# A change to a kernel

A Trainium2 kernel in raw Bass for eight cores. Each change is traced through the code before it is run; then its result is given, and at the end why.

## The inputs

The reference program's inputs, by name, type and shape, before any split over the cores:

~~~text
x: float32 [8, 1024, 128]
adj: int32 [1024, 1024]
L0_gnn_Wq: float32 [128, 128]
L0_gnn_bq: float32 [128]
L0_gnn_Wk: float32 [128, 128]
L0_gnn_bk: float32 [128]
L0_gnn_Wv: float32 [128, 128]
L0_gnn_bv: float32 [128]
L0_gnn_Wo: float32 [128, 128]
L0_gnn_bo: float32 [128]
L0_gnn_gamma: float32 [128]
L0_gnn_beta: float32 [128]
L1_gnn_W: float32 [128, 128]
L1_gnn_a: float32 [256, 1]
L2_gnn_wq: float32 [128, 128]
L2_gnn_bq: float32 [128]
L2_gnn_wk: float32 [128, 128]
L2_gnn_bk: float32 [128]
L2_gnn_wv: float32 [128, 128]
L2_gnn_bv: float32 [128]
L2_gnn_wo: float32 [128, 128]
L2_gnn_bo: float32 [128]
L3_gnn_W: float32 [8, 128, 16]
L3_gnn_a_src: float32 [8, 16]
L3_gnn_a_dst: float32 [8, 16]
L3_gnn_beta_tilde: float32 []
L3_gnn_W_out: float32 [128, 128]
~~~

## The kernel

This version passes the check below. Parts that the changes do not touch are left out, as marked.

~~~python
from contextlib import ExitStack
import numpy as np
import concourse.bass as bass
from concourse import mybir
F32 = mybir.dt.float32
F32R = mybir.dt.float32r
BF16 = mybir.dt.bfloat16
I32 = mybir.dt.int32
ACT = mybir.ActivationFunctionType
ALU = mybir.AluOpType
AX = mybir.AxisListType
P = 128
B, N, D = 8, 1024, 128
T = N // P
HALF = 512
NH = N // HALF
H0, DH0 = 4, 32
H3, DH3 = 8, 16
SLOT3 = 32
SCALE = 1.0 / float(np.sqrt(DH0))
E_HI, E_LO = float(np.exp(10.0)), float(np.exp(-10.0))
BIG = 1e38
FLOOR = -1e30
ALPHA = 0.2
PRIOR_EPS = 1e-6
LN_EPS = 1e-5
EXP_AND_LN = 6
RING = 6
UNITS0 = 2 * NH * T
CHUNKS0 = NH * T
CAPPED = range(7, 28, 4)
O0_AT = 24
PREPARE_AT = 1
MASK_AHEAD = 3
EDGES_AT = 4
EDGES_EARLY = 3
UNITS2 = T * H0
EARLY_HEADS = 1
WARM = 4
COPY_LAG, T_LAG, VALUES_LAG = 2, 1, 1
PT_RING = 8
CHUNKS3 = H3 * T // 4
O3_LAG = 2
REFILL = 3
SHARED = (3, 5, 9, 12)
FACTORS_SPREAD = (2, 3, 0, 1, 6, 7, 4, 5)
FACTORS_KEPT = (3, 2, 6, 7)
def by_gpsimd(n):
    return (2, 3) if n in SHARED else (3,)
POOL_ORDER = [(n, k) for n in range(CHUNKS3) for k in by_gpsimd(n)]
VECTOR_ORDER = [(0, 2), (1, 2), (0, 0), (0, 1), (1, 0), (1, 1)]
VECTOR_ORDER += [(n, k) for n in range(2, T - 2) for k in range(4) if k not in by_gpsimd(n)]
VECTOR_ORDER += [(n, k) for k in range(4) for n in range(T - 2, T) if k not in by_gpsimd(n)]
VECTOR_ORDER += [(n, k) for n in range(T, CHUNKS3) for k in range(4) if k not in by_gpsimd(n)]
def tiles_until(order, n):
    return 1 + max(at for at, (m, _) in enumerate(order) if m <= n)
WQ, WK, WV, WO = 0, 1, 2, 3
WOUT3 = 8
MATRICES = ["L0_gnn_Wq", "L0_gnn_Wk", "L0_gnn_Wv", "L0_gnn_Wo", "L2_gnn_wq", "L2_gnn_wk", "L2_gnn_wv",
            "L2_gnn_wo", "L3_gnn_W_out"]
COLS = ["L0_gnn_bq", "L0_gnn_bk", "L2_gnn_bq", "L2_gnn_bk"]
ROWS = ["L0_gnn_bv", "L0_gnn_bo", "L0_gnn_gamma", "L0_gnn_beta", "L2_gnn_bv", "L2_gnn_bo",
        "L1_gnn_a", "L3_gnn_a_src", "L3_gnn_a_dst"]
SQUARE = len(MATRICES)
BV0, BO0, GAMMA, BETA, BV2, BO2, A1, _, A3_SRC, A3_DST = range(10)
SIGNALS = (
    "x_in weights0_in weights_in rows_in x_stored "
    "consts biased "
    "mask0_ready edge_relu amax_t cap_ready mask1_ready "
    "amax_tr amax_row amax_b adjf "
    "beta_e beta_ready wa_ready "
    "g_ready edge_ready maskN_ready v3_zero "
    "dve_link act_link pool_link "
    "k_psum q_psum k_hi q_hi k_split q_split stack_psum k_stacked q_stacked "
    "var_ready isd_ready h_ready hT_psum hT_ready v_psum v_ready "
# ... lines 76 to 79 left out
    "d3_psum s3_psum v3_psum dmax3_ready s3_shifted r3_ready sums3_read dmaxb3_psum dm3_ready c3_ready nc3_ready "
    "r3_psum fac3_ready v3_ready "
    "p3_ready t3_ready p3_pool pv3_done o3_ready on3_psum on3_read cn3_ready cT3_psum cT3_ready o3_psum x_done")
class Links:
    def __init__(self, eng, sem):
        self.eng, self.sem, self.n = eng, sem, 0
    def __call__(self, ins):
        self.n += 1
        ins.then_inc(self.sem, 1)
        self.eng.wait_ge(self.sem, self.n)
def blocks(ap):
    return ap.rearrange("p (t d) -> p t d", d=P)
def spread(ap, n):
    return ap.unsqueeze(2).broadcast_to((ap.shape[0], ap.shape[1], n))
def repeat(ap, n):
    return ap.unsqueeze(1).broadcast_to((ap.shape[0], n, ap.shape[1]))
def build(nc, a, out):
    with ExitStack() as ctx:
        def sb(name, shape, dt=F32):
            return ctx.enter_context(nc.sbuf_tensor(name, shape, dt))
        def sem(name):
            return ctx.enter_context(nc.semaphore(name))
# ... lines 102 to 110 left out
        rows = sb("rows", [P, A3_DST + 1, P])
        wa1 = sb("wa1", [P, 2])
        ident = sb("ident", [P, P])
        ones = sb("ones", [P, P])
        beta3 = sb("beta3", [P, 4])
        identB = sb("identB", [P, P], BF16)
        onesB = sb("onesB", [P, 1], BF16)
        largest = sb("largest", [P, T])
        pick_k = sb("pick_k", [P, H0, 5, DH0], F32R)
        pick_q = sb("pick_q", [P, H0, 6, DH0], F32R)
        amax = sb("amax", [P, 8])
        xin = sb("xin", [P, N])
        xs = sb("xs", [P, N])
        hn = sb("hn", [P, N])
        hT = sb("hT", [P, N])
        vn = sb("vn", [P, N])
        ring = sb("ring", [P, RING, N])
        pair = sb("pair", [P, 2, N])
        tA, tB, tC = (sb(n, [P, N]) for n in ("tA", "tB", "tC"))
        pT = [tA[:], tC[:], xin[:], pair[:, 0, :], pair[:, 1, :], tB[:], hn[:], hT[:]]
        mask_free = maskB[:].rearrange("p t n -> p (t n)").bitcast(F32)
        fac3 = {3: pair[:, 0, :], 7: pair[:, 1, :], 6: xin[:], 2: mask_free[:, 0:N]}
        empty_row = mask_free[0:1, N:2 * N]
        scratch = pair[:, 1, :]
        cn3 = hn[:]
        v3 = sb("v3", [P, T, H3, SLOT3])
        bnst = sb("bnst", [P, T, 6])
        mv = sb("mv", [P, T, 2])
        veps, lnv, isd, nwt, rstd = (sb(n, [P, T]) for n in ("veps", "lnv", "isd", "nwt", "rstd"))
        dmax1 = sb("dmax1", [P, 2])
        small1 = sb("small1", [P, 4, T])
        small2 = sb("small2", [P, 3, UNITS2])
        dm1, c1, d1, rz1 = (small1[:, i, :] for i in range(4))
        v1 = pair[:].rearrange("p a (t c) -> p (a t) c", c=256)
        tiles1 = [ring[:, i, :] for i in range(RING)] + [xin[:], vn[:]]
        nm2, z2, rz2 = (small2[:, i, :] for i in range(3))
        adj_stage = v3[:].rearrange("p t h f -> p (t h f)").rearrange("p (s n) -> p s n", s=2)
        dmax3 = sb("dmax3", [P, 2])
        diag3 = sb("diag3", [P, H3])
        hsum = sb("hsum", [P, NH])
        dmaxb3 = sb("dmaxb3", [P, H3])
        sv3 = vn[:, 0:H3 * SLOT3]
        dm3, c3, d3, nc3, rz3 = (vn[:, HALF // 2 + i * T * H3:HALF // 2 + (i + 1) * T * H3] for i in range(5))
        dm3, c3, d3, nc3 = (t.rearrange("p (t h) -> p t h", h=H3) for t in (dm3, c3, d3, nc3))
        rz3 = rz3.rearrange("p (g w) -> p g w", g=2)
        with (nc.sbuf_tensor("parts", [P, 4, N], F32R) as parts,
              nc.sbuf_tensor("stacks", [P, 2 * H0, N], F32R) as stacks):
            k_parts, q_parts = parts[:, 0:2, :], parts[:, 2:4, :]
            ks, qs = stacks[:, 0:H0, :], stacks[:, H0:2 * H0, :]
        tiles3 = sb("tiles3", [P, 4 + 2 * H0, N])
        ring3 = [ring[:, i, :] for i in range(RING)] + [hT[:], tC[:]] + [tiles3[:, i, :] for i in range(4)]
        pool_ring3 = [tiles3[:, 4 + i, :] for i in range(2 * H0)]
        psum = ctx.enter_context(nc.psum_tensor("psum", [P, 3, N], F32))
        acc = ctx.enter_context(nc.psum_tensor("acc", [P, NH, HALF], F32))
        def slot0(u):
            return (u if u < O0_AT else u + 1) % 3
        slot = [psum[:, i, :] for i in range(3)]
        def cap(u):
            return pair[:, 0, CAPPED.index(u) % 2 * HALF:(CAPPED.index(u) % 2 + 1) * HALF]
        def stack_at(k, i, h, of_q):
            if (k, i) == (0, 1):
                return acc[:, of_q, :]
            return slot[(2 + 2 * h + of_q) % 3][:, i * HALF:(i + 1) * HALF]
        def stacked(k, i, h):
            return (NH * k + i) * H0 + h + 1
        def tile3(n, k):
            if k in by_gpsimd(n):
                return pool_ring3[POOL_ORDER.index((n, k)) % len(pool_ring3)]
            return ring3[VECTOR_ORDER.index((n, k)) % len(ring3)]
        sums3 = [acc[:].rearrange("p i c -> p (i c)"), slot[2]]
        sums3_nat = [sums3[0], slot[1]]
        sums1 = [slot[2].rearrange("p (t c) -> p t c", c=256), acc[:].rearrange("p i (t c) -> p (i t) c", c=256)]
        hx = hn[:]
        rzs = tB[:].rearrange("p (r c) -> p r c", r=2)
        part0 = tC[:].rearrange("p (r c) -> p r c", r=2)
        ctx0 = xs
        S = {name: sem(name) for name in SIGNALS.split()}
        adjT_in = [sem(f"adjT_in{c}") for c in range(T)]
        adj_in = [sem(f"adj_in{i}") for i in range(2)]
        block = ctx.enter_context(nc.Block())
        @block.sync
        def _(sp):
            sp.dma_start(xin[:].rearrange("p (t d) -> p t d", d=D),
                         a["x"].rearrange("(t p) d -> p t d", p=P)).then_inc(S["x_in"], 16)
            sp.dma_start(wT[:, 0:4, :], a["matrices"][:, 0:4, :]).then_inc(S["weights0_in"], 16)
            with nc.allow_non_contiguous_dma("a few columns, once"):
                sp.dma_start(cols[:], a["columns"]).then_inc(S["weights0_in"], 16)
            for c in range(T):
                sp.dma_start(edge[:, c, :].bitcast(I32), a["adjT"][c * P:(c + 1) * P, :]).then_inc(adjT_in[c], 16)
                if c == 1:
                    sp.dma_start(rows[:].rearrange("p r c -> p (r c)"),
                                 a["rows"].broadcast_to((P, (A3_DST + 1) * P))).then_inc(S["rows_in"], 16)
# ... lines 203 to 219 left out
        def _(pool):
# ... lines 221 to 237 left out
            pool.tensor_tensor(blocks(hn[:]), blocks(hn[:]), repeat(rows[:, BO0, :], T), ALU.add)
            pool.tensor_tensor(blocks(xin[:]), blocks(xin[:]), repeat(rows[:, BETA, :], T),
                               ALU.add).then_inc(S["biased"], 1)
            def edge_mask(c):
                pool.wait_ge(S["edge_relu"], c + 1)
                pool.tensor_scalar(mask1[:, c, :], edge[:, c, :], 0.0, None, ALU.is_gt).then_inc(S["mask1_ready"], 1)
            def upper_bound(u):
                half, c = u // 2 // T, u // 2 % T
                if half == 0:
                    pool.wait_ge(S["mask0_ready"], c + 1)
                if CAPPED.index(u) >= 2:
                    pool.wait_ge(S["p0_ready"], CAPPED[CAPPED.index(u) - 2] + 1)
                pool.tensor_scalar(cap(u), maskB[:, c, half * HALF:(half + 1) * HALF], E_HI, E_LO, ALU.add,
                                   ALU.max).then_inc(S["cap_ready"], 1)
            for m in range(CHUNKS0):
                for u in (2 * m + 4, 2 * m + 5):
                    if u in CAPPED:
                        upper_bound(u)
                if m % T and m < CHUNKS0 - 1:
                    half = slice(m // T * HALF, (m // T + 1) * HALF)
                    pool.wait_ge(S["ctx0_read"], m + 1)
# ... lines 259 to 269 left out
            pool.wait_ge(S["maskN_ready"], T)
            pool.memset(v3[:], 0.0).then_inc(S["v3_zero"], 1)
            pool.wait_ge(S["h_ready"], 6)
            pool.tensor_tensor(blocks(xs[:]), blocks(xs[:]), repeat(rows[:, BO2, :], T),
# ... lines 274 to 276 left out
                pool.tensor_tensor(edge[:, c, :], edge[:, c, :], mask1[:, c, :], ALU.mult).then_inc(S["edge_ready"], 1)
            pool.wait_ge(S["edge_ready"], T)
            for n in range(CHUNKS3):
                for k in by_gpsimd(n):
                    tile = tile3(n, k)
                    pool.wait_ge(S["t3_ready"], POOL_ORDER.index((n, k)) + 1)
                    pool.tensor_tensor(tile, tile, edge[:, n % T, :], ALU.mult).then_inc(S["p3_pool"], 1)
        @block.tensor
        def _(pe):
            mm = nc.tensor.matmul
            def transpose_blocks(dst, src):
                for t in range(T):
                    last = nc.tensor.transpose(dst[:, t * P:(t + 1) * P], src[:, t * P:(t + 1) * P], ident[:])
                return last
            def transpose_half(dst, src, i):
                for t in range(i * T // 2, (i + 1) * T // 2):
                    last = nc.tensor.transpose(dst[:, t * P:(t + 1) * P], src[:, t * P:(t + 1) * P], ident[:])
                return last
            def keep_clock(dst, products):
                for _ in range(products):
                    mm(dst, ident[:], ident[:], start=True, stop=True)
            def h_transposed(layer, i, dst):
                pe.wait_ge(S["h_ready"], 2 * layer + i + 1)
                transpose_half(dst, hx, i).then_inc(S["hT_psum"], 1)
            def project_T(layer, dst, w, i):
                pe.wait_ge(S["hT_ready"], 2 * layer + i + 1)
                return mm(dst[:, i * HALF:(i + 1) * HALF], w, hT[:, i * HALF:(i + 1) * HALF],
                          start=True, stop=True)
            def project_rows(dst, lhs, w, i):
                for t in range(i * T // 2, (i + 1) * T // 2):
                    last = mm(dst[:, t * P:(t + 1) * P], lhs[:, t * P:(t + 1) * P], w, start=True, stop=True)
                return last
            def project_values(k):
                for i in range(2):
                    last = project_rows(acc[:].rearrange("p i c -> p (i c)"), hT, wT[:, 4 * k + WV, :], i)
                last.then_inc(S["v_psum"], 1)
            def stack_heads(k, i, heads=range(H0)):
                cs = slice(i * HALF, (i + 1) * HALF)
                for s in range(2 * heads[0], 2 * heads[-1] + 2):
# ... lines 316 to 319 left out
                    if s < 2:
                        pe.wait_ge(S["q_split" if of_q else "k_split"], NH * k + i + 1)
                    if (k, i) == (0, 1):
                        if h:
                            pe.wait_ge(S["q_stacked" if of_q else "k_stacked"], stacked(k, i, h - 1))
                    elif s >= 3:
                        pe.wait_ge(S["q_stacked" if (s - 3) % 2 else "k_stacked"], stacked(k, i, (s - 3) // 2))
                    dst = stack_at(k, i, h, of_q)
                    mm(dst, flat[:, shift * DH0:shift * DH0 + P], parts[:, 0, cs], start=True, stop=False)
                    mm(dst, flat[:, 0:P], parts[:, 1, cs], start=False, stop=True).then_inc(S["stack_psum"], 1)
            def queries_keys(k):
                for i in range(NH):
# ... lines 332 to 343 left out
            def layer0():
                def scores(u):
# ... lines 346 to 350 left out
                    elif u >= 3:
                        pe.wait_ge(S["e0_done"], u - 2 if u < O0_AT or u >= O0_AT + 3 else u - 1)
                    if u % 2 == 0 and half == 0:
                        pe.wait_ge(S["mask0_ready"], c + 1)
# ... lines 355 to 431 left out
            def layer2():
                def scores(w):
                    blk, h = w // H0, w % H0
                    if w >= 2:
                        pe.wait_ge(S["nm2_ready"], w - 1)
                    for i in range(NH):
                        cs = slice(i * HALF, (i + 1) * HALF)
                        last = mm(slot[1 - w % 2][:, cs], qs[:, h, blk * P:(blk + 1) * P], ks[:, h, cs],
                                  start=True, stop=True)
                    last.then_inc(S["s2_ready"], 1)
                def transposed(w):
                    pe.wait_ge(S["p2_ready"], w + 1)
                    for i, copied in enumerate(("t2_even", "t2_odd")):
                        if w:
                            pe.wait_ge(S[copied], w)
                        transpose_half(slot[2], ring[:, w % RING, :], i).then_inc(S["t2_psum"], 1)
                def values(blk, part):
# ... lines 449 to 452 left out
                    for c in range(part * T // H0, (part + 1) * T // H0):
                        for h in range(H0):
                            last = mm(acc[h * DH0:(h + 1) * DH0, blk // 4, blk % 4 * P:(blk % 4 + 1) * P],
                                      vn[:, c * P + h * DH0:c * P + (h + 1) * DH0],
                                      pT[(H0 * blk + h) % PT_RING][:, c * P:(c + 1) * P],
# ... lines 458 to 473 left out
                def degrees(i):
                    for c in range(T):
                        last = mm(slot[2][0:1, i * HALF:(i + 1) * HALF], onesB[:],
                                  mask1[:, c, i * HALF:(i + 1) * HALF], start=(c == 0), stop=(c == T - 1))
                    last.then_inc(S["degree_psum"], 1)
                for w in range(UNITS2, UNITS2 + VALUES_LAG + H0):
                    values((w - VALUES_LAG) // H0 - 1, (w - VALUES_LAG) % H0)
                    if w == UNITS2 + VALUES_LAG + 1:
                        pe.wait_ge(S["rz2_ready"], 1)
                        for i in range(2):
                            transpose_half(slot[0], tA, i).then_inc(S["rzT2_psum"], 1)
                for i in range(2):
                    pe.wait_ge(S["ctx2_ready"], i + 1)
                    project_rows(slot[1], tC, wT[:, 4 + WO, :], i).then_inc(S["o2_psum"], 1)
                degrees(0)
                degrees(1)
                keep_clock(acc[:, 0, 0:P], 10)
            def layer3():
                for i in range(NH):
# ... lines 493 to 499 left out
                for i in range(NH):
                    mm(acc[:, 1, 0:P], hsum[:, i:i + 1].broadcast_to((P, P)), w3[:, 0:P],
                       start=(i == 0), stop=(i == 1))
                for t in range(T):
                    if t == T // 2:
                        pe.wait_ge(S["dmax3_ready"], 1)
                        mm(acc[:, 0, 0:H3], ones[:], diag3[:], start=True, stop=True).then_inc(S["dmaxb3_psum"], 1)
                    last = mm(psum[:, t // 4, t % 4 * 256:t % 4 * 256 + P + H3], hT[:, t * P:(t + 1) * P], w3[:],
                              start=True, stop=True)
                last.then_inc(S["v3_psum"], 1)
                def row_factors(h, dst):
                    for i in range(NH):
                        cs = slice(i * HALF, (i + 1) * HALF)
                        if h == 2:
                            pe.wait_ge(S["r3_ready"], i + 1)
                        last = mm(dst[i], ident[:, h * DH3:h * DH3 + 1].broadcast_to((P, P)), tB[:, cs],
                                  start=True, stop=True)
                    last.then_inc(S["r3_psum"], 1)
                accs = [acc[:, i, :] for i in range(NH)]
                slots = [[slot[k][:, i * HALF:(i + 1) * HALF] for i in range(NH)] for k in range(3)]
                pe.wait_ge(S["sums3_read"], 1)
                row_factors(2, slots[2])
                row_factors(3, accs)
                pe.wait_ge(S["v3_ready"], 1)
                row_factors(0, slots[0])
                row_factors(1, slots[1])
                for n in range(CHUNKS3):
                    g, c = n // T, n % T
                    if n == T - REFILL:
                        for k in range(2):
                            pe.wait_ge(S["p3_ready"], VECTOR_ORDER.index((T - 1, k)) + 1)
                            row_factors(4 + k, slots[k])
                    if c == 0:
                        pe.wait_ge(S["fac3_ready"], 1 if g == 0 else 4)
                        for i in range(NH):
                            mm(sums3[g][:, i * HALF:(i + 1) * HALF], sv3[0:1, g * P:(g + 1) * P],
                               empty_row[:, i * HALF:(i + 1) * HALF], start=True, stop=False)
                    pe.wait_ge(S["p3_ready"], tiles_until(VECTOR_ORDER, n))
                    pe.wait_ge(S["p3_pool"], tiles_until(POOL_ORDER, n))
                    for i in range(NH):
                        for h in range(4):
                            last = mm(sums3[g][32 * h:32 * h + 32, i * HALF:(i + 1) * HALF], v3[:, c, 4 * g + h, :],
                                      tile3(n, h)[:, i * HALF:(i + 1) * HALF],
                                      start=False, stop=(c == T - 1))
                        if n == CHUNKS3 - 1 and i == 0:
                            last.then_inc(S["pv3_done"], 1)
                    last.then_inc(S["pv3_done"], 1)
                    if n in (1, 4):
                        pe.wait_ge(S["fac3_ready"], 2 if n == 1 else 3)
                        row_factors(6 if n == 1 else 7, slots[2])
                    if n == T + O3_LAG:
                        pe.wait_ge(S["o3_ready"], 1)
                        transpose_blocks(sums3_nat[0], tA).then_inc(S["on3_psum"], 1)
                for i in range(2):
                    pe.wait_ge(S["o3_ready"], i + 2)
                    transpose_half(sums3_nat[1], tC, i).then_inc(S["on3_psum"], 1)
                pe.wait_ge(S["on3_read"], 1)
                for i in range(2):
                    pe.wait_ge(S["cn3_ready"], i + 1)
                    transpose_half(sums3[0], cn3, i).then_inc(S["cT3_psum"], 1)
                for i in range(2):
                    pe.wait_ge(S["cT3_ready"], i + 1)
                    project_rows(slot[0], tA, wT[:, WOUT3, :], i).then_inc(S["o3_psum"], 1)
            pe.wait_ge(S["consts"], 1)
            keep_clock(slot[0][:, 0:P], 8)
            queries_keys(0)
            pe.wait_ge(S["weights_in"], n_weights)
            layer0()
            layer1()
            queries_keys(1)
            layer2()
            layer3()
        @block.scalar
        def _(act):
            link = Links(act, S["act_link"])
            go = nc.scalar.activation
            act.add_instruction(mybir.InstLoadActFuncSet(act_func_set_id=EXP_AND_LN,
                                                         name=nc.get_next_instruction_name(),
                                                         engine=mybir.EngineType.Activation))
            isds = [0]
            def inverse_deviation(i):
                ts = slice(i * T // 2, (i + 1) * T // 2)
                isds[0] += 1
                act.wait_ge(S["var_ready"], isds[0])
                link(go(lnv[:, ts], veps[:, ts], ACT.Ln))
                go(isd[:, ts], lnv[:, ts], ACT.Exp, scale=-0.5).then_inc(S["isd_ready"], 1)
            def h_transposed(layer, halves=range(2), at=0):
                for i in halves:
                    act.wait_ge(S["hT_psum"], 2 * layer + i + 1)
                    cs = slice(i * HALF, (i + 1) * HALF)
                    src = acc[:, i, :] if layer == 1 else slot[at][:, cs]
                    go(hT[:, cs], src, ACT.Relu, accum_out=hsum[:, i:i + 1]).then_inc(S["hT_ready"], 1)
            def upper_parts(k, i):
                cs = slice(i * HALF, (i + 1) * HALF)
                act.wait_ge(S["k_psum"], NH * k + i + 1)
                go(k_parts[:, 0, cs], slot[0][:, cs], ACT.Identity,
                   bias=cols[:, 2 * k + 1:2 * k + 2]).then_inc(S["k_hi"], 1)
                act.wait_ge(S["q_psum"], NH * k + i + 1)
                go(q_parts[:, 0, cs], slot[1][:, cs], ACT.Identity,
                   bias=cols[:, 2 * k:2 * k + 1]).then_inc(S["q_hi"], 1)
            def stacked_keys(k, i, heads=range(H0)):
                cs = slice(i * HALF, (i + 1) * HALF)
                for h in heads:
                    act.wait_ge(S["stack_psum"], 2 * stacked(k, i, h) - 1)
                    go(ks[:, h, cs], stack_at(k, i, h, 0), ACT.Copy).then_inc(S["k_stacked"], 1)
            def softplus():
                act.wait_ge(S["beta_e"], 1)
                link(go(beta3[:, 1:2], beta3[:, 1:2], ACT.Exp, scale=-1.0))
                go(beta3[:, 1:2], beta3[:, 1:2], ACT.Ln, bias=1.0).then_inc(S["beta_ready"], 1)
            def layer0():
                def weights(u):
                    act.wait_ge(S["s0_ready"], u + 1)
                    if u >= RING:
                        act.wait_ge(S["pv0_done"], (u - RING) // 2 + 1)
                    go(ring[:, u % RING, :], slot[slot0(u)], ACT.Exp, scale=SCALE).then_inc(S["e0_done"], 1)
                def inverse_sums(m):
                    act.wait_ge(S["z0_done"], m + 1)
                    if m >= 2:
                        act.wait_ge(S["ctx0_read"], m - 1)
                    go(rzs[:, m % 2, :], acc[:, 1, :], ACT.Ln).then_inc(S["z0_read"], 1)
                    act.wait_ge(S["z0_read"], m + 1)
                    go(rzs[:, m % 2, :], rzs[:, m % 2, :], ACT.Exp, scale=-1.0).then_inc(S["rz0_ready"], 1)
# ... lines 622 to 637 left out
            def edge_powers(chunks):
                for c in chunks:
                    act.wait_ge(S["mask1_ready"], c + 1)
                    link(go(edge[:, c, :], edge[:, c, :], ACT.Ln, scale=amax[:, 3:4], bias=amax[:, 4:5]))
                    go(edge[:, c, :], edge[:, c, :], ACT.Exp, scale=beta3[:, 2:3]).then_inc(S["g_ready"], 1)
            def layer1():
                edge_powers(range(1, EDGES_EARLY))
                act.wait_ge(S["s1_shifted"], 1)
                go(tB[:, 0:HALF], tA[:, 0:HALF], ACT.Exp, scale=-(1 - ALPHA)).then_inc(S["r1_ready"], 1)
                act.wait_ge(S["dm1_ready"], 1)
                go(c1, dm1, ACT.Exp, scale=1 - ALPHA)
                go(d1, dm1, ACT.Exp, scale=ALPHA).then_inc(S["c1_ready"], 1)
                act.wait_ge(S["s1_shifted"], 2)
                go(tB[:, HALF:N], tA[:, HALF:N], ACT.Exp, scale=-(1 - ALPHA)).then_inc(S["r1_ready"], 1)
                edge_powers(range(EDGES_EARLY, T))
                def negative(i):
                    cs = slice(i * HALF, (i + 1) * HALF)
                    act.wait_ge(S["neg1_ready"], i + 1)
                    go(tC[:, cs], tC[:, cs], ACT.Exp).then_inc(S["e1_ready"], 1)
                negative(0)
                inverse_deviation(0)
# ... lines 659 to 666 left out
            def layer2():
                def weights(w):
                    act.wait_ge(S["nm2_ready"], w + 1)
                    go(ring[:, w % RING, :], ring[:, w % RING, :], ACT.Exp, scale=-1.0,
                       bias=nm2[:, w:w + 1], accum_out=z2[:, w:w + 1]).then_inc(S["p2_ready"], 1)
                def copy_odd(w):
                    act.wait_ge(S["t2_psum"], 2 * w + 2)
                    if w >= PT_RING:
                        act.wait_ge(S["pv2_done"], (w - PT_RING) // H0 + 1)
                    go(pT[w % PT_RING][:, HALF:N], slot[2][:, HALF:N], ACT.Copy).then_inc(S["t2_odd"], 1)
                for w in range(UNITS2):
                    if w >= COPY_LAG:
# ... lines 679 to 682 left out
                for i in range(2):
                    cs = slice(i * HALF, (i + 1) * HALF)
                    act.wait_ge(S["rzT2_psum"], i + 1)
                    go(tC[:, cs], slot[0][:, cs], ACT.Copy).then_inc(S["rzT2_ready"], 1)
                for i in range(2):
                    inverse_deviation(i)
                act.wait_ge(S["nm2_ready"], UNITS2)
                for i in range(2):
                    cs = slice(i * HALF, (i + 1) * HALF)
                    act.wait_ge(S["degree_psum"], i + 1)
                    go(empty_row[:, cs], slot[2][0:1, cs], ACT.Relu, scale=-1.0,
                       bias=1.0).then_inc(S["empty_ready"], 1)
            def layer3():
                for i in range(2):
                    cs = slice(i * HALF, (i + 1) * HALF)
                    act.wait_ge(S["s3_shifted"], i + 1)
                    go(tB[:, cs], tA[:, cs], ACT.Exp, scale=-(1 - ALPHA)).then_inc(S["r3_ready"], 1)
                act.wait_ge(S["dm3_ready"], 1)
                go(c3, dm3, ACT.Exp, scale=1 - ALPHA)
                go(d3, dm3, ACT.Exp, scale=ALPHA).then_inc(S["c3_ready"], 1)
                def keep_factors(h, src):
                    act.wait_ge(S["r3_psum"], FACTORS_SPREAD.index(h) + 1)
                    go(fac3[h], src, ACT.Copy).then_inc(S["fac3_ready"], 1)
                accs = acc[:].rearrange("p i c -> p (i c)")
                act.wait_ge(S["nc3_ready"], 1)
                keep_factors(3, accs)
                for n in range(CHUNKS3):
                    g, c = n // T, n % T
                    for k in by_gpsimd(n):
                        h = 4 * g + k
                        before = POOL_ORDER.index((n, k)) - len(pool_ring3)
                        if before >= 0:
                            act.wait_ge(S["pv3_done"], POOL_ORDER[before][0] + 1)
                        act.wait_ge(S["fac3_ready"], FACTORS_KEPT.index(h) + 1)
                        tile = tile3(n, k)
                        link(go(tile, fac3[h], ACT.Relu, bias=nc3[:, c, h:h + 1]))
                        go(tile, tile, ACT.Identity, bias=c3[:, c, h:h + 1]).then_inc(S["t3_ready"], 1)
                    if n == 1:
                        act.wait_ge(S["p3_ready"], VECTOR_ORDER.index((1, 2)) + 1)
                        keep_factors(2, slot[2])
                    if n in (4, 6):
                        keep_factors(6 if n == 4 else 7, slot[2])
                    if n == T + O3_LAG:
                        act.wait_ge(S["pv3_done"], T)
                        go(tA[:], sums3[0], ACT.Copy).then_inc(S["o3_ready"], 1)
                for i in range(2):
                    act.wait_ge(S["pv3_done"], CHUNKS3 + i)
                    cs = slice(i * HALF, (i + 1) * HALF)
                    go(tC[:, cs], sums3[1][:, cs], ACT.Copy).then_inc(S["o3_ready"], 1)
                for i in range(2):
                    cs = slice(i * HALF, (i + 1) * HALF)
                    act.wait_ge(S["cT3_psum"], i + 1)
                    go(tA[:, cs], sums3[0][:, cs], ACT.Copy).then_inc(S["cT3_ready"], 1)
            for i in range(NH):
                inverse_deviation(i)
            act.wait_ge(S["weights0_in"], 2 * 16)
            for i in range(NH):
                h_transposed(0, [i], at=2)
                upper_parts(0, i)
            stacked_keys(0, 0)
            layer0()
            h_transposed(1, [0])
            inverse_deviation(1)
            inverse_deviation(1)
            act.wait_ge(S["beta_e"], 2)
            act.wait_ge(S["adjf"], 1)
            edge_powers(range(1))
            h_transposed(1, [1])
            layer1()
            stacked_keys(1, 1)
            layer2()
            h_transposed(3)
            layer3()
        @block.vector
        def _(v):
            link = Links(v, S["dve_link"])
            isds = [0]
            def half_blocks(i):
                return range(T) if i is None else range(i * T // 2, (i + 1) * T // 2)
            def norm_stats(i, src):
                ts = half_blocks(i)
                for t in ts:
                    last = v.bn_stats(bnst[:, t, :], src[:, t * P:(t + 1) * P])
                link(last)
                for t in ts:
                    last = v.bn_aggr(mv[:, t, :], bnst[:, t, :])
                link(last)
                cs = slice(ts[0], ts[-1] + 1)
                v.tensor_scalar(veps[:, cs], mv[:, cs, 1], LN_EPS, None, ALU.add).then_inc(S["var_ready"], 1)
            def inverse_std(i):
                ts = half_blocks(i)
                cs = slice(ts[0], ts[-1] + 1)
                isds[0] += 1
                v.wait_ge(S["isd_ready"], isds[0])
                link(v.tensor_tensor(nwt[:, cs], isd[:, cs], isd[:, cs], ALU.mult))
                link(v.scalar_tensor_tensor(out=nwt[:, cs], in0=nwt[:, cs], scalar=-0.5, in1=veps[:, cs],
                                            op0=ALU.mult, op1=ALU.mult))
                link(v.scalar_tensor_tensor(out=rstd[:, cs], in0=nwt[:, cs], scalar=1.5, in1=isd[:, cs],
                                            op0=ALU.add, op1=ALU.mult))
            def norm_apply(i, dst, src):
                inverse_std(i)
                for t in half_blocks(i):
                    bs = slice(t * P, (t + 1) * P)
                    last = v.tensor_scalar(dst[:, bs], src[:, bs], mv[:, t, 0:1], rstd[:, t:t + 1],
                                           ALU.subtract, ALU.mult)
                return last
            def values(k):
                v.wait_ge(S["v_psum"], k + 1)
                if k == 0:
                    v.wait_ge(S["rows_in"], 16)
                v.tensor_tensor(blocks(vn[:]), blocks(acc[:].rearrange("p i c -> p (i c)")),
                                repeat(rows[:, (BV0, BV2)[k], :], T), ALU.add).then_inc(S["v_ready"], 1)
            def layer0_mask(c):
                v.wait_ge(adjT_in[c], 16)
                v.tensor_scalar(maskB[:, c, :], edge[:, c, :].bitcast(I32), 0.0, -BIG, ALU.is_equal,
                                ALU.mult).then_inc(S["mask0_ready"], 1)
            def lower_parts(k, i):
                cs = slice(i * HALF, (i + 1) * HALF)
                for parts, src, col, hi, done in ((k_parts, slot[0], 2 * k + 1, "k_hi", "k_split"),
                                                  (q_parts, slot[1], 2 * k, "q_hi", "q_split")):
                    v.wait_ge(S[hi], NH * k + i + 1)
                    v.scalar_tensor_tensor(out=parts[:, 1, cs], in0=src[:, cs], scalar=cols[:, col:col + 1],
                                           in1=parts[:, 0, cs].bitcast(F32), op0=ALU.add,
                                           op1=ALU.subtract).then_inc(S[done], 1)
            def stacked_queries(k, i, heads=range(H0)):
                cs = slice(i * HALF, (i + 1) * HALF)
                for h in heads:
                    if (k, i, h) == (0, 0, 2):
                        values(k)
                    v.wait_ge(S["stack_psum"], 2 * stacked(k, i, h))
                    v.tensor_copy(qs[:, h, cs], stack_at(k, i, h, 1)).then_inc(S["q_stacked"], 1)
            def edges_as_floats(c):
                v.tensor_scalar(edge[:, c, :], edge[:, c, :].bitcast(I32), 0.0, 0.0, ALU.max, ALU.max,
                                accum_out=largest[:, c:c + 1]).then_inc(S["edge_relu"], 1)
# ... lines 817 to 830 left out
            def softplus_start():
                link(v.tensor_scalar(beta3[:, 1:2], beta3[:, 0:1], -1.0, None, ALU.mult))
                v.tensor_scalar(beta3[:, 3:4], beta3[:, 0:1], 0.0, None, ALU.max)
                link(v.tensor_tensor(beta3[:, 1:2], beta3[:, 1:2], beta3[:, 0:1], ALU.max))
                v.sem_inc(S["beta_e"], 1)
            def softplus_end():
                v.wait_ge(S["beta_ready"], 1)
                v.tensor_tensor(beta3[:, 2:3], beta3[:, 1:2], beta3[:, 3:4], ALU.add).then_inc(S["beta_e"], 1)
            def layer0():
                def clip(u):
                    v.wait_ge(S["e0_done"], u + 1)
                    tile = ring[:, u % RING, :]
                    if u in CAPPED:
                        heads = tile.rearrange("p (h q) -> p h q", h=2)
                        v.wait_ge(S["cap_ready"], CAPPED.index(u) + 1)
                        v.scalar_tensor_tensor(out=heads, in0=heads, scalar=E_LO, in1=repeat(cap(u), 2),
                                               op0=ALU.max, op1=ALU.min).then_inc(S["p0_ready"], 1)
                    else:
                        v.tensor_scalar(tile, tile, E_LO, E_HI, ALU.max, ALU.min).then_inc(S["p0_ready"], 1)
                def scale(m):
                    v.wait_ge(S["rz0_ready"], m + 1)
                    v.wait_ge(S["pv0_done"], m + 1)
                    half = slice(m // T * HALF, (m // T + 1) * HALF)
                    if m % T and m >= 2 and (m - 2) % T:
                        v.wait_ge(S["ctx0_added"], (m - 2) - (m - 2) // T)
                    dst = part0[:, m % 2, :] if m % T else ctx0[:, half]
                    v.tensor_tensor(dst, acc[:, 0, :], rzs[:, m % 2, :], ALU.mult).then_inc(S["ctx0_read"], 1)
                def residual(i):
                    cs = slice(i * HALF, (i + 1) * HALF)
                    v.wait_ge(S["biased"], 1)
                    v.wait_ge(S["o0_psum"], i + 1)
                    link(v.tensor_tensor(tA[:, cs], slot[O0_AT % 3 if i == 0 else 0][:, cs], hn[:, cs], ALU.add))
                    v.sem_inc(S["o0_read"], 1)
                def centre(i):
                    for t in half_blocks(i):
                        bs = slice(t * P, (t + 1) * P)
                        last = v.scalar_tensor_tensor(out=tA[:, bs], in0=tA[:, bs], scalar=mv[:, t, 0:1],
                                                      in1=rows[:, GAMMA, :], op0=ALU.subtract, op1=ALU.mult)
                    link(last)
                def scale_and_add(i):
                    inverse_std(i)
                    for t in half_blocks(i):
                        bs = slice(t * P, (t + 1) * P)
                        last = v.scalar_tensor_tensor(out=xs[:, bs], in0=tA[:, bs], scalar=rstd[:, t:t + 1],
                                                      in1=xin[:, bs], op0=ALU.mult, op1=ALU.add)
                    link(last)
# ... lines 877 to 927 left out
            def layer1():
# ... lines 929 to 948 left out
                for i in range(2):
# ... lines 950 to 952 left out
                    link(v.tensor_tensor(blocks(tA[:, cs]), sums1[i][:, :, 0:P], spread(rz1[:, ts], P), ALU.mult))
                    v.tensor_scalar(tC[:, cs], tA[:, cs], 0.0, None, ALU.min).then_inc(S["neg1_ready"], 1)
                    link(v.scalar_tensor_tensor(out=tA[:, cs], in0=tA[:, cs], scalar=0.0, in1=xs[:, cs],
                                                op0=ALU.max, op1=ALU.add))
# ... lines 957 to 963 left out
            def layer2():
                def row_max(w):
                    v.wait_ge(S["s2_ready"], w + 1)
                    v.wait_ge(S["maskN_ready"], w // H0 + 1)
                    if w >= RING:
                        v.wait_ge(S["t2_psum"], 2 * (w - RING + 1))
                    v.tensor_tensor_reduce(out=ring[:, w % RING, :], in0=slot[1 - w % 2], in1=maskB[:, w // H0, :],
                                           scale=-SCALE, scalar=-FLOOR, op0=ALU.add, op1=ALU.min,
                                           accum_out=nm2[:, w:w + 1]).then_inc(S["nm2_ready"], 1)
                def copy_even(w):
                    v.wait_ge(S["t2_psum"], 2 * w + 1)
                    if w >= PT_RING:
                        v.wait_ge(S["pv2_done"], (w - PT_RING) // H0 + 1)
                    v.tensor_copy(pT[w % PT_RING][:, 0:HALF], slot[2][:, 0:HALF]).then_inc(S["t2_even"], 1)
# ... lines 978 to 986 left out
                v.wait_ge(S["pv2_done"], T - 1)
                v.tensor_copy(tA[:].rearrange("p (w d) -> p w d", d=DH0), spread(rz2, DH0)).then_inc(S["rz2_ready"], 1)
                for i in range(2):
                    cs = slice(i * HALF, (i + 1) * HALF)
                    v.wait_ge(S["rzT2_ready"], i + 1)
                    v.wait_ge(S["pv2_done"], (i + 1) * T // 2)
                    v.tensor_tensor(tC[:, cs], acc[:, i, :], tC[:, cs], ALU.mult).then_inc(S["ctx2_ready"], 1)
                v.wait_ge(S["biased"], 2)
                for i in range(2):
# ... lines 996 to 1001 left out
            def layer3():
# ... lines 1003 to 1010 left out
                for i in range(2):
                    cs = slice(i * HALF, (i + 1) * HALF)
                    v.tensor_scalar(tA[:, cs], slot[2][:, cs], dmax3[:, 0:1], -100.0, ALU.add,
                                    ALU.max).then_inc(S["s3_shifted"], 1)
                v.wait_ge(S["v3_psum"], 1)
                view = psum[:, 0:2, :].rearrange("p s (k c) -> p (s k) c", c=256)
                v.wait_ge(S["dmaxb3_psum"], 1)
                link(v.tensor_copy(dmaxb3[:], acc[:, 0, 0:H3]))
                v.tensor_tensor(dm3, view[:, :, P:P + H3], repeat(dmaxb3[:], T),
                                ALU.subtract).then_inc(S["dm3_ready"], 1)
                sums = sv3.rearrange("p (h f) -> p h f", h=H3)
                v.tensor_scalar(sums[:, :, DH3], ones[:, 0:H3], float(N), None, ALU.mult)
                v.tensor_copy(sums[:, :, 0:DH3], acc[:, 1, 0:P].rearrange("p (h f) -> p h f",
                              h=H3)).then_inc(S["sums3_read"], 1)
                v.wait_ge(S["c3_ready"], 1)
                v.tensor_scalar(nc3, c3, -1.0, None, ALU.mult).then_inc(S["nc3_ready"], 1)
                v.wait_ge(S["v3_zero"], 1)
                v.tensor_copy(v3[:, :, :, DH3], d3)
                d3w = spread(d3.rearrange("p t h -> p (t h)"), DH3).rearrange("p (t h) f -> p t h f", h=H3)
                v.tensor_tensor(v3[:, :, :, 0:DH3], view[:, :, 0:P].rearrange("p t (h f) -> p t h f", h=H3), d3w,
                                ALU.mult).then_inc(S["v3_ready"], 1)
                def normalise(g, i):
                    ts = half_blocks(i)
                    ws = slice(4 * ts[0], 4 * ts[-1] + 4)
                    nat = sums3_nat[g].rearrange("p (w c) -> p w c", c=SLOT3)
                    link(v.reciprocal(rz3[:, g, ws], nat[:, ws, DH3]))
                    dst = blocks(cn3)[:, ts[0]:ts[-1] + 1, g * 64:g * 64 + 64]
                    return v.tensor_tensor(dst.rearrange("p t (h f) -> p t h f", h=4),
                                           nat[:, ws, 0:DH3].rearrange("p (t h) f -> p t h f", h=4),
                                           spread(rz3[:, g, ws], DH3).rearrange("p (t h) f -> p t h f", h=4), ALU.mult)
                for at, (n, k) in enumerate(VECTOR_ORDER):
                    g, c = n // T, n % T
                    h = 4 * g + k
                    if g == 0:
                        v.wait_ge(S["edge_ready"], c + 1)
                    if at >= len(ring3):
                        v.wait_ge(S["pv3_done"], VECTOR_ORDER[at - len(ring3)][0] + 1)
                    if k == 2 and n > 1:
                        v.wait_ge(S["fac3_ready"], FACTORS_KEPT.index(h) + 1)
                    elif c == 0:
                        v.wait_ge(S["r3_psum"], FACTORS_SPREAD.index(h) + 1)
                    fac = fac3[h] if k == 2 and n > 1 else slot[k]
                    v.scalar_tensor_tensor(out=tile3(n, k), in0=fac, scalar=c3[:, c, h:h + 1],
                                           in1=edge[:, c, :], op0=ALU.max, op1=ALU.mult).then_inc(S["p3_ready"], 1)
                    if (n, k) == (T + O3_LAG + 2, 1):
                        v.wait_ge(S["on3_psum"], 1)
                        link(normalise(0, None))
                        v.sem_inc(S["on3_read"], 1)
                for i in range(2):
                    v.wait_ge(S["on3_psum"], i + 2)
                    normalise(1, i).then_inc(S["cn3_ready"], 1)
                for i in range(2):
                    cs = slice(i * HALF, (i + 1) * HALF)
                    v.wait_ge(S["o3_psum"], i + 1)
                    v.tensor_tensor(xs[:, cs], xs[:, cs], slot[0][:, cs], ALU.add).then_inc(S["x_done"], 1)
            v.wait_ge(S["x_in"], 16)
            for i in range(NH):
                norm_stats(i, xin)
            for i in range(NH):
                norm_apply(i, hx, xin).then_inc(S["h_ready"], 1)
            v.wait_ge(S["weights0_in"], 2 * 16)
            for i in range(NH):
                lower_parts(0, i)
            layer0_mask(0)
            stacked_queries(0, 0)
            layer0()
# ... lines 1077 to 1097 left out
def kernel(**inputs):
    import concourse.bacc as bacc
    from concourse.bass_utils import run_bass_kernel_spmd
    per_core = lay_out(inputs)
    nc = bacc.Bacc("TRN2", target_bir_lowering=False, num_devices=1)
    aps = {name: nc.dram_tensor(f"in_{name}", value.shape, mybir.dt.from_np(value.dtype), kind="ExternalInput").ap()
           for name, value in per_core[0].items()}
    out = nc.dram_tensor("out_0", (N, D), F32, kind="ExternalOutput").ap()
    build(nc, aps, out)
    maps = [{f"in_{name}": value for name, value in arrays.items()} for arrays in per_core]
    results = run_bass_kernel_spmd(nc, maps, core_ids=list(range(B))).results
    return np.stack([results[core]["out_0"] for core in range(B)])
~~~

## The check

Each version is built for the chip and then run in the instruction-level simulator with its race detector on. The run must end, and the outputs must be finite and agree with the reference within bounds. A version can fail by a data race, a semaphore race, a deadlock, NaN or inf, wrong values, a read of memory that it has not written, or a refusal by the build. The simulator fills memory that was never written with NaN and refuses most reads of bytes that still belong to an earlier tile. The race detector takes semaphore waits and drains, with what follows from them, as order. Queue order serves between TensorE's matmuls and transposes, except in the row-tile case below; on another engine it does not order a compute instruction's write after an earlier compute instruction's read, whatever the distance. It also counts as data races, when nothing orders them, two engines on one PSUM bank and 32-partition quadrant, reads included; two matmuls from different row tiles of one tiling mode into one bank and quadrant; and two Pool instructions in which different Q7 cores both read or both write the same 16 partitions, the cores being counted from each operand's start partition. A wait on an engine's compute instruction covers its earlier compute instructions. Most reads of SBUF or PSUM bytes last written under another tensor's name are refused, padding included.

## Change 1, to the kernel above

~~~diff
--- before.py
+++ after.py
@@ -40,18 +40,19 @@
 COPY_LAG, T_LAG, VALUES_LAG = 2, 1, 1
 PT_RING = 8
 CHUNKS3 = H3 * T // 4
-O3_LAG = 2
 REFILL = 3
-SHARED = (3, 5, 9, 12)
-FACTORS_SPREAD = (2, 3, 0, 1, 6, 7, 4, 5)
-FACTORS_KEPT = (3, 2, 6, 7)
+SHARED = (2, 5, 9, 11, 13)
+FACTORS_SPREAD = (2, 3, 0, 1, 7, 4, 5, 6)
+FACTORS_KEPT = (3, 7, 2, 6)
 def by_gpsimd(n):
     return (2, 3) if n in SHARED else (3,)
 POOL_ORDER = [(n, k) for n in range(CHUNKS3) for k in by_gpsimd(n)]
 VECTOR_ORDER = [(0, 2), (1, 2), (0, 0), (0, 1), (1, 0), (1, 1)]
 VECTOR_ORDER += [(n, k) for n in range(2, T - 2) for k in range(4) if k not in by_gpsimd(n)]
 VECTOR_ORDER += [(n, k) for k in range(4) for n in range(T - 2, T) if k not in by_gpsimd(n)]
-VECTOR_ORDER += [(n, k) for n in range(T, CHUNKS3) for k in range(4) if k not in by_gpsimd(n)]
+VECTOR_ORDER += [(T, 0), (T, 1), (T + 1, 0), (T + 1, 1), (T, 2)]
+VECTOR_ORDER += [(n, k) for n in range(T + 2, CHUNKS3 - 2) for k in range(4) if k not in by_gpsimd(n)]
+VECTOR_ORDER += [(n, k) for k in range(4) for n in range(CHUNKS3 - 2, CHUNKS3) if k not in by_gpsimd(n)]
 def tiles_until(order, n):
     return 1 + max(at for at, (m, _) in enumerate(order) if m <= n)
 WQ, WK, WV, WO = 0, 1, 2, 3
@@ -177,8 +178,8 @@
             if k in by_gpsimd(n):
                 return pool_ring3[POOL_ORDER.index((n, k)) % len(pool_ring3)]
             return ring3[VECTOR_ORDER.index((n, k)) % len(ring3)]
-        sums3 = [acc[:].rearrange("p i c -> p (i c)"), slot[2]]
-        sums3_nat = [sums3[0], slot[1]]
+        sums3 = acc[:].rearrange("p i c -> p (i c)")
+        sums3_nat = [slot[0], slot[1]]
         sums1 = [slot[2].rearrange("p (t c) -> p t c", c=256), acc[:].rearrange("p i (t c) -> p (i t) c", c=256)]
         hx = hn[:]
         rzs = tB[:].rearrange("p (r c) -> p r c", r=2)
@@ -523,40 +524,43 @@
                 pe.wait_ge(S["v3_ready"], 1)
                 row_factors(0, slots[0])
                 row_factors(1, slots[1])
+                pe.wait_ge(S["fac3_ready"], 1)
+                row_factors(7, accs)
                 for n in range(CHUNKS3):
                     g, c = n // T, n % T
                     if n == T - REFILL:
-                        for k in range(2):
+                        for k in range(3):
                             pe.wait_ge(S["p3_ready"], VECTOR_ORDER.index((T - 1, k)) + 1)
                             row_factors(4 + k, slots[k])
+                    if n == CHUNKS3 - 2:
+                        pe.wait_ge(S["o3_ready"], 1)
+                        pe.wait_ge(S["p3_ready"], VECTOR_ORDER.index((CHUNKS3 - 1, 0)) + 1)
+                        transpose_blocks(sums3_nat[0], tA).then_inc(S["on3_psum"], 1)
                     if c == 0:
-                        pe.wait_ge(S["fac3_ready"], 1 if g == 0 else 4)
+                        if g == 0:
+                            pe.wait_ge(S["fac3_ready"], 2)
+                        else:
+                            pe.wait_ge(S["o3_ready"], 1)
                         for i in range(NH):
-                            mm(sums3[g][:, i * HALF:(i + 1) * HALF], sv3[0:1, g * P:(g + 1) * P],
+                            mm(sums3[:, i * HALF:(i + 1) * HALF], sv3[0:1, g * P:(g + 1) * P],
                                empty_row[:, i * HALF:(i + 1) * HALF], start=True, stop=False)
                     pe.wait_ge(S["p3_ready"], tiles_until(VECTOR_ORDER, n))
                     pe.wait_ge(S["p3_pool"], tiles_until(POOL_ORDER, n))
                     for i in range(NH):
                         for h in range(4):
-                            last = mm(sums3[g][32 * h:32 * h + 32, i * HALF:(i + 1) * HALF], v3[:, c, 4 * g + h, :],
+                            last = mm(sums3[32 * h:32 * h + 32, i * HALF:(i + 1) * HALF], v3[:, c, 4 * g + h, :],
                                       tile3(n, h)[:, i * HALF:(i + 1) * HALF],
                                       start=False, stop=(c == T - 1))
                         if n == CHUNKS3 - 1 and i == 0:
                             last.then_inc(S["pv3_done"], 1)
                     last.then_inc(S["pv3_done"], 1)
-                    if n in (1, 4):
-                        pe.wait_ge(S["fac3_ready"], 2 if n == 1 else 3)
-                        row_factors(6 if n == 1 else 7, slots[2])
-                    if n == T + O3_LAG:
-                        pe.wait_ge(S["o3_ready"], 1)
-                        transpose_blocks(sums3_nat[0], tA).then_inc(S["on3_psum"], 1)
                 for i in range(2):
                     pe.wait_ge(S["o3_ready"], i + 2)
                     transpose_half(sums3_nat[1], tC, i).then_inc(S["on3_psum"], 1)
                 pe.wait_ge(S["on3_read"], 1)
                 for i in range(2):
                     pe.wait_ge(S["cn3_ready"], i + 1)
-                    transpose_half(sums3[0], cn3, i).then_inc(S["cT3_psum"], 1)
+                    transpose_half(slot[2], cn3, i).then_inc(S["cT3_psum"], 1)
                 for i in range(2):
                     pe.wait_ge(S["cT3_ready"], i + 1)
                     project_rows(slot[0], tA, wT[:, WOUT3, :], i).then_inc(S["o3_psum"], 1)
@@ -717,22 +721,23 @@
                         tile = tile3(n, k)
                         link(go(tile, fac3[h], ACT.Relu, bias=nc3[:, c, h:h + 1]))
                         go(tile, tile, ACT.Identity, bias=c3[:, c, h:h + 1]).then_inc(S["t3_ready"], 1)
-                    if n == 1:
+                    if n == 0:
+                        keep_factors(7, accs)
                         act.wait_ge(S["p3_ready"], VECTOR_ORDER.index((1, 2)) + 1)
                         keep_factors(2, slot[2])
-                    if n in (4, 6):
-                        keep_factors(6 if n == 4 else 7, slot[2])
-                    if n == T + O3_LAG:
+                    if n == T:
+                        keep_factors(6, slot[2])
+                    if n == T + 1:
                         act.wait_ge(S["pv3_done"], T)
-                        go(tA[:], sums3[0], ACT.Copy).then_inc(S["o3_ready"], 1)
+                        go(tA[:], sums3, ACT.Copy).then_inc(S["o3_ready"], 1)
                 for i in range(2):
                     act.wait_ge(S["pv3_done"], CHUNKS3 + i)
                     cs = slice(i * HALF, (i + 1) * HALF)
-                    go(tC[:, cs], sums3[1][:, cs], ACT.Copy).then_inc(S["o3_ready"], 1)
+                    go(tC[:, cs], sums3[:, cs], ACT.Copy).then_inc(S["o3_ready"], 1)
                 for i in range(2):
                     cs = slice(i * HALF, (i + 1) * HALF)
                     act.wait_ge(S["cT3_psum"], i + 1)
-                    go(tA[:, cs], sums3[0][:, cs], ACT.Copy).then_inc(S["cT3_ready"], 1)
+                    go(tA[:, cs], slot[2][:, cs], ACT.Copy).then_inc(S["cT3_ready"], 1)
             for i in range(NH):
                 inverse_deviation(i)
             act.wait_ge(S["weights0_in"], 2 * 16)
@@ -1049,10 +1054,9 @@
                         v.wait_ge(S["fac3_ready"], FACTORS_KEPT.index(h) + 1)
                     elif c == 0:
                         v.wait_ge(S["r3_psum"], FACTORS_SPREAD.index(h) + 1)
-                    fac = fac3[h] if k == 2 and n > 1 else slot[k]
-                    v.scalar_tensor_tensor(out=tile3(n, k), in0=fac, scalar=c3[:, c, h:h + 1],
+                    v.scalar_tensor_tensor(out=tile3(n, k), in0=slot[k], scalar=c3[:, c, h:h + 1],
                                            in1=edge[:, c, :], op0=ALU.max, op1=ALU.mult).then_inc(S["p3_ready"], 1)
-                    if (n, k) == (T + O3_LAG + 2, 1):
+                    if (n, k) == (CHUNKS3 - 1, 1):
                         v.wait_ge(S["on3_psum"], 1)
                         link(normalise(0, None))
                         v.sem_inc(S["on3_read"], 1)
~~~

### Trace

1. Hunks in order.
- Constants: `O3_LAG` goes; `SHARED` is (2,5,9,11,13); `FACTORS_SPREAD`, `FACTORS_KEPT` and the second half of `VECTOR_ORDER` change.
- `sums3` is now `acc` for both groups; `sums3_nat` is slots 0 and 1.
- PE: `row_factors(7, accs)` moves before the loop; 4, 5, 6 come at n=5; group 1 waits `o3_ready` 1; the group 0 transpose comes at n=14 into slot 0; the `cn3` transposes go to slot 2.
- ACT: factors 7 and 2 are kept at n=0, 6 at n=8; the `acc` copy into `tA` is at n=9; the last copies read `acc` and slot 2.
- Vector: every k=2 tile reads `slot[2]`; `normalise(0)` follows (15,1).

2. Orders by hand. `VECTOR_ORDER`: 0 (0,2), 1 (1,2), 2-5 (0,0),(0,1),(1,0),(1,1), 6-7 n=2, 8-10 n=3, 11-13 n=4, 14-15 n=5, 16 (6,0), 17 (7,0), 18 (6,1), 19 (7,1), 20 (6,2), 21 (7,2), 22 (8,0), 23 (8,1), 24 (9,0), 25 (9,1), 26 (8,2), 27-29 n=10, 30-31 n=11, 32-34 n=12, 35-36 n=13, 37 (14,0), 38 (15,0), 39 (14,1), 40 (15,1), 41 (14,2), 42 (15,2). Is (9,2) lost from the hand-written list? 9 is in `SHARED`, so Pool makes it. `POOL_ORDER`: 0, 1, then (2,2) at 2, (2,3) at 3, (5,2) at 6, (8,3) at 10, (9,2) at 11, (9,3) at 12, (13,2) at 17, (15,3) at 20. 43 + 21 = 64 tiles, complete.

3. Do the factor counts match issue? PE issues 2, 3, 0, 1, 7, then 4, 5, 6: `FACTORS_SPREAD` exactly, so `r3_psum` is 5 for 7 and 6, 7, 8 for 4, 5, 6. ACT keeps 3, 7, 2, 6: `FACTORS_KEPT` exactly. Each semaphore has one incrementing engine.

4. `acc` at the start. `row_factors(3, accs)` follows `sums3_read`, by which Vector has read `dmaxb3` and the sums. PE waits `fac3_ready` 1 (ACT has copied 3), then writes 7. ACT's `keep_factors(7, accs)` waits `r3_psum` 5. PE waits `fac3_ready` 2 before the start=True matmul into `acc`. No two engines meet in those banks. ACT's (0,3) tile before it needs only `fac3_ready` 1.

5. Is `fac3[7]`, `pair[:, 1, :]`, free that early? In layer 2 it is pT[4], read by PE; `r3_psum` 5 covers PE's earlier reads. `scratch` has the same bytes and its uses are in left-out lines; any Vector use in front of `nc3_ready` is covered by ACT's wait on it. `fac3[2]` is `mask_free[:, 0:N]`: Vector's `row_max` reads also precede `nc3_ready`; `empty_row` is columns N to 2N, disjoint.

6. Slot 2 now has Vector and ACT readers: can they collide? The PSUM page of the Trainium skill makes even read against read on one bank and quadrant an error. Vector reads it for (0,2) and (1,2). ACT waits `VECTOR_ORDER.index((1, 2)) + 1` = 2, then copies factor 2. Vector's next k=2 tile is (3,2), which still executes `v.wait_ge(S["fac3_ready"], FACTORS_KEPT.index(h) + 1)` = 3, that very copy. The kept wait is thus what separates them. For factor 6, PE waits `p3_ready` 22, so (7,2) is done and, through its chain, ACT's copy too. ACT waits `r3_psum` 8 and copies; (8,2) waits `fac3_ready` 4. Tiles 22 to 25 read only slots 0 and 1.

7. Slots 0 and 1 at the refill: PE waits 18 for (7,0), 20 for (7,1). (8,0) waits `r3_psum` 6 and (8,1) 7.

8. Can PE at n=5 starve Vector? It needs tile 21. The ring has 12 tiles, so tile 21 waits on tile 9, (3,1), `pv3_done` 4; tile 20 on (3,0), also 4; tile 13 on (1,2), 2. PE has given 5. Tile 26 waits on tile 14, (5,0), `pv3_done` 6, after the refill has been issued. No cycle.

9. Group switch. PE at n=8 waits `o3_ready` 1, which ACT gives in its trip 9. Before it ACT needs: (8,3) reuses (2,2), `pv3_done` 3; factor 6, `r3_psum` 8; (9,2) reuses (2,3), 3, with `fac3_ready` 4 already its own; (9,3) reuses (3,3), 4; then `pv3_done` 8. PE reaches 8 with Vector tiles up to 21 and Pool tiles up to (7,3), all before this in ACT's stream. It closes. The copy of `acc` is complete before the start=True matmul clears group 0's bits. `tA` was earlier read by ACT itself for `r3_ready`; PE waited on that and ACT on `r3_psum`, so the write after that read is ordered.

10. Middle of group 1. PE n=8 and n=9 both need `p3_ready` 27. Tile 29 waits on (7,0), 8; tile 31 on (7,1), 8; tile 34 on (8,0), 9; tile 36 on (9,0), 10. Pool: (10,3) reuses (4,3), 5; (13,2) reuses (7,3), 8; (15,3) reuses (9,3), 10. PE is always able to supply these.

11. n=14. PE waits `p3_ready` 39, tile 38 (15,0), the last factor reader of slot 0. Tile 38 waits on (8,2), 9, and tile 37 on (9,1), 10; PE has 14. The transpose gives `on3_psum` 1. Vector after tile 40 waits on it, normalises from slot 0, then makes 41 and 42, which wait on (10,2), 11, and (11,0), 12. PE needs 42 for n=14 only after issuing the transpose. No cycle. The transpose's start clears bits in slot 0's banks only; the open group is in `acc`.

12. Tail. `pv3_done` is 16 after i=0 and 17 after i=1 of n=15; ACT copies each `acc` bank after it is final. `tC` is ring slot 7: tiles 7, 19, 31; tile 31 is (11,1), long consumed. Slot 1 is rewritten after `p3_ready` 43, past (15,1). Slot 2 takes `cn3` after 43, past (15,2). ACT reads slot 2's halves on `cT3_psum` 1 and 2, separate banks. `project_rows(slot[0], ...)` follows `on3_read` 1, which comes after the linked `normalise(0)`. Is `normalise(1, i)` within a bank? Half i takes 16 groups of 32 columns, 512 columns, one bank.

13. Legality and names. The k=2 instruction has in0 in PSUM and in1 in SBUF, one PSUM input. Printed uses of `O3_LAG` and of the list form of `sums3` are all replaced. Parts of layer3 are left out; the verdict does not rest on them. `row_factors(7)` reads `tB`, ready since h=2's waits and not rewritten in the printed lines.

14. Weighing. No fault was found in counts, banks, ring reuse or progress. The riskiest new access is Vector's read of `slot[2]` next to ACT's `keep_factors` copies; the retained `fac3_ready` wait for `k == 2 and n > 1` closes it. The version is expected to pass.

Verdict before the run: it passes the check (chance of passing: 90 in 100).

### Result

The version passed the check. It also gave the right result on a Trainium2 chip.

## Why change 1 passed

A near version failed with a data race:

~~~text
PsumBankConflict: PSUM bank conflict (core 0): Activation READ(psum) and the earlier DVE READ(psum) both use PSUM bank 4, partitions 0-31, and nothing orders them: the earlier instruction is DVE instruction #432 and engine Activation is only synchronized with DVE instructions through #421.
[cut]
~~~

From that version to this one (the hunks that bear on the fault; 3 others are left out):

~~~diff
--- before.py
+++ after.py
@@ -42,7 +42,7 @@
 CHUNKS3 = H3 * T // 4
 REFILL = 3
-SHARED = (2, 4, 6, 9, 11, 13)
+SHARED = (2, 5, 9, 11, 13)
 FACTORS_SPREAD = (2, 3, 0, 1, 7, 4, 5, 6)
-FACTORS_KEPT = (3, 7)
+FACTORS_KEPT = (3, 7, 2, 6)
 def by_gpsimd(n):
     return (2, 3) if n in SHARED else (3,)
@@ -130,5 +131,5 @@
         pT = [tA[:], tC[:], xin[:], pair[:, 0, :], pair[:, 1, :], tB[:], hn[:], hT[:]]
         mask_free = maskB[:].rearrange("p t n -> p (t n)").bitcast(F32)
-        fac3 = {3: pair[:, 0, :], 7: pair[:, 1, :]}
+        fac3 = {3: pair[:, 0, :], 7: pair[:, 1, :], 6: xin[:], 2: mask_free[:, 0:N]}
         empty_row = mask_free[0:1, N:2 * N]
         scratch = pair[:, 1, :]
@@ -720,12 +718,15 @@
                         if before >= 0:
                             act.wait_ge(S["pv3_done"], POOL_ORDER[before][0] + 1)
-                        if k == 2:
-                            act.wait_ge(S["r3_psum"], FACTORS_SPREAD.index(h) + 1)
-                        else:
-                            act.wait_ge(S["fac3_ready"], FACTORS_KEPT.index(h) + 1)
+                        act.wait_ge(S["fac3_ready"], FACTORS_KEPT.index(h) + 1)
                         tile = tile3(n, k)
-                        link(go(tile, slot[2] if k == 2 else fac3[h], ACT.Relu, bias=nc3[:, c, h:h + 1]))
+                        link(go(tile, fac3[h], ACT.Relu, bias=nc3[:, c, h:h + 1]))
                         go(tile, tile, ACT.Identity, bias=c3[:, c, h:h + 1]).then_inc(S["t3_ready"], 1)
+                    if n == 0:
+                        keep_factors(7, accs)
+                        act.wait_ge(S["p3_ready"], VECTOR_ORDER.index((1, 2)) + 1)
+                        keep_factors(2, slot[2])
                     if n == T:
+                        keep_factors(6, slot[2])
+                    if n == T + 1:
                         act.wait_ge(S["pv3_done"], T)
                         go(tA[:], sums3, ACT.Copy).then_inc(S["o3_ready"], 1)
@@ -1050,5 +1051,7 @@
                     if at >= len(ring3):
                         v.wait_ge(S["pv3_done"], VECTOR_ORDER[at - len(ring3)][0] + 1)
-                    if c == 0:
+                    if k == 2 and n > 1:
+                        v.wait_ge(S["fac3_ready"], FACTORS_KEPT.index(h) + 1)
+                    elif c == 0:
                         v.wait_ge(S["r3_psum"], FACTORS_SPREAD.index(h) + 1)
                     v.scalar_tensor_tensor(out=tile3(n, k), in0=slot[k], scalar=c3[:, c, h:h + 1],
~~~

Slot 2 could most easily have broken: Vector reads `in0=slot[k]` for every k=2 tile, and ACT reads the same banks in `keep_factors(2, slot[2])` and `keep_factors(6, slot[2])`. The deciding rule is in the check text, the message and the skill's PSUM page: two engines on one bank and quadrant conflict, even read against read.

Each ACT read is fenced on both sides. For factor 2, ACT first waits for `VECTOR_ORDER.index((1, 2)) + 1` = 2 tiles, and (3,2) waits for `fac3_ready` 3. For factor 6, PE waits for `p3_ready` 22, which covers (7,2). ACT then waits for `r3_psum` 8, and (8,2) waits for `fac3_ready` 4.

The near version had ACT read `slot[2] if k == 2 else fac3[h]` for each shared k=2 tile, behind an `r3_psum` wait that does not order it after Vector's reads of that same factor. Vector waited on `r3_psum` only `if c == 0`. Its message names ACT and DVE reads of bank 4, likely the first half of slot 2. ACT was synchronized only through DVE #421 when #432 had already read. The tile pair is not named; it is likely one of ACT's `Relu` reads against a Vector k=2 tile.

The trace in hindsight. Step 6 decided it: it named ACT and Vector both reading slot 2, and closed that with `p3_ready` 2 and 22 and `fac3_ready` 3 and 4. A recount gives the same 43 Vector and 21 Pool positions, the same ring predecessors and the same thresholds 39, 42 and 43. Steps 5 and 13 touch left-out lines, on `scratch` and parts of `layer3`. The pass settles those doubts for the simulator, and the correct run on the chip supports it there.

To carry over. When a factor in PSUM is read by two engines in turn, check that each read by one engine is ordered after the other's previous read and before its next one, because a wait on the producing matmul covers only the reads that PE had waited for before it, and none of the other engine's reads after it.
